# A change to a kernel

A Trainium2 kernel in Tile for eight cores. Each change is traced through the code before it is run; then its result is given, and at the end why.

## The inputs

From the reference program:

~~~python
kernel_name = 'mk_audio_tower_d1_tok_audfeat512_r4_913191'
~~~

The reference program's inputs, by name, type and shape, before any split over the cores:

~~~text
x: bfloat16 [16, 32, 750]
L0_tok_W_ve: bfloat16 [128, 32]
L0_tok_b_ve: bfloat16 [128]
L0_tok_W_lin: bfloat16 [128, 128]
L0_tok_b_lin: bfloat16 [128]
L0_attn_wq: bfloat16 [128, 128]
L0_attn_bq: bfloat16 [128]
L0_attn_wk: bfloat16 [128, 128]
L0_attn_bk: bfloat16 [128]
L0_attn_wv: bfloat16 [128, 128]
L0_attn_bv: bfloat16 [128]
L0_attn_wg: bfloat16 [128, 128]
L0_attn_bg: bfloat16 [128]
L0_ffn_Wr: bfloat16 [128, 8]
L0_ffn_W1: bfloat16 [8, 128, 512]
L0_ffn_b1: bfloat16 [8, 512]
L0_ffn_W2: bfloat16 [8, 512, 128]
L0_ffn_b2: bfloat16 [8, 128]
~~~

## The kernel

This version passes the check below.

~~~python
import numpy as np
import ml_dtypes
import concourse.bass as bass
from concourse import mybir
from concourse.libnrt import PhysicalAddress, logical_to_physical_core_id
from concourse.kernels.custom_comms.operand import get_peer_info
from concourse.kernels.custom_comms.mesh import tile_mesh_allgather_device, tile_mesh_alltoall_device
F32 = mybir.dt.float32
BF = mybir.dt.bfloat16
A = mybir.ActivationFunctionType
OP = mybir.AluOpType
X = mybir.AxisListType.X
GROUPS = [list(range(8))]
NB, T, E, H = 2, 750, 128, 8
C = 125
NCH = 6
NT = 12
CAP = 1024
SLOT = 64
def input_shard_spec():
    return {"x": (("core_a", "core_b", "hbm"), None, None)}
LIM = 11.5
GRID = [0.4, 1.1, 1.25, 1.35, 1.45, 1.6, 2.2]
COARSE, FINE = 1, 4
def _search_consts():
    e = np.array([-LIM] + GRID + [LIM])
    w = np.diff(e)
    steps = [(j + 1) * 8.0 ** -(k + 1) for k in range(COARSE + FINE) for j in range(7)]
    row = np.concatenate([GRID, w[:7], [-LIM], w[1:] - w[:-1], [w[0]], [CAP - 0.5] * 4, [2 * CAP - 1 - 8 * NT * C] * 3, [CAP - 0.5] * 7, steps])
    return np.tile(row, (128, 1)).astype(np.float32)
def _consts():
    gam = 1.0 - 2.0 ** (-5.0 - np.arange(H, dtype=np.float64))
    t = np.arange(T)
    hd = np.repeat(np.arange(H), 16)
    ga = gam[hd]
    qt = 0.25 * ga[:, None] ** (-t[None, :].astype(np.float64))
    vt = np.zeros((128, NCH, 128))
    for n in range(NCH):
        vt[:C, n] = 0.5 * ga[None, :] ** (n * C + np.arange(C)[:, None])
    eye = np.eye(128)
    u = np.full(128, 128.0 ** -0.5)
    w = u - eye[127]
    rot = eye - 2.0 * np.outer(w, w) / (w @ w)
    rot0 = rot.copy()
    rot0[127] = 0.0
    def split(m):
        hi = m.astype(ml_dtypes.bfloat16).astype(np.float64)
        return hi, m - hi
    r0h, r0l = split(rot0.T)
    rh, rl = split(rot)
    mask = np.zeros((128, C))
    mask[:C] = (np.arange(C)[:, None] >= np.arange(C)[None, :])
    incl = (np.arange(128)[:, None] <= np.arange(C)[None, :])
    iota = np.tile(np.repeat(np.arange(1, SLOT + 1), 2), (128, 1))
    bm = (hd[:, None] == hd[None, :]).astype(np.float64)
    eo = np.stack([hd % 2 == 0, hd % 2 == 1], axis=1)
    a = np.concatenate([eye, r0h, r0l, np.full((128, 128), 1.0 / 128), rh, rl, eo], axis=1)
    par = np.stack([np.arange(128) % 2 == 0, np.arange(128) % 2 == 1], axis=1)
    b = np.concatenate([mask, incl, np.ones((128, 128)), iota, bm, par], axis=1)
    bf = ml_dtypes.bfloat16
    return a.astype(bf), b.astype(bf), qt.astype(np.float32), vt.reshape(128, -1).astype(np.float32)
def kernel(tc, ins, outs):
    nc = tc.nc
    out = outs[0]
    v, s, p, g = nc.vector, nc.scalar, nc.tensor, nc.gpsimd
    ca_np, cb_np, qtab_np, vtab_np = _consts()
    d_ca = nc.inline_tensor(ca_np, name="c_a")
    d_cb = nc.inline_tensor(cb_np, name="c_b")
    sc_np = _search_consts()
    d_sc = nc.inline_tensor(sc_np, name="c_sc")
    d_qt = nc.inline_tensor(qtab_np, name="c_qt")
    d_vt = nc.inline_tensor(vtab_np, name="c_vt")
    d_one = nc.inline_tensor(np.ones((1, NB * T), ml_dtypes.bfloat16), name="c_one")
    d_zero = nc.inline_tensor(np.zeros((128, 384), ml_dtypes.bfloat16), name="c_zero")
    nosync = mybir.DependencyInfo(mybir.DependencyClass.NoSync, mybir.DependencyReason.DATA)
    def after(ins, prev, why):
        tc.add_manual_dep(ins.ins, prev.ins.name, nosync, reason=why)
    with tc.sbuf_pool(name="cst", bufs=1) as cp, tc.sbuf_pool(name="wk", bufs=2) as wp:
        def ct(shape, dt, name):
            return cp.tile(shape, dt, name=name)
        xs = ct([64, T], BF, "xs")
        nc.sync.dma_start(out=xs[:], in_=ins["x"].rearrange("b c t -> (b c) t"))
        ca = ct([128, ca_np.shape[1]], BF, "ca")
        nc.scalar.dma_start(out=ca[:], in_=d_ca[:, :])
        wn = ct([128, 5, 128], BF, "wn")
        names = ["L0_tok_W_lin", "L0_attn_wq", "L0_attn_wk", "L0_attn_wv", "L0_attn_wg"]
        nc.sync.dma_start(out=wn[:, 0, :], in_=ins[names[0]][:, :])
        wvez = ct([128, 2, 65], BF, "wvez")
        blz = ct([128, 65], BF, "blz")
        v.memset(wvez[:], 0.0)
        v.memset(blz[:], 0.0)
        for b in range(2):
            nc.sync.dma_start(out=wvez[:, b, 32 * b:32 * b + 32], in_=ins["L0_tok_W_ve"][:, :])
        bve = ct([128, 1], BF, "bve")
        nc.sync.dma_start(out=bve[:], in_=ins["L0_tok_b_ve"].rearrange("(p o) -> p o", o=1))
        wr = ct([128, 8], BF, "wr")
        nc.gpsimd.dma_start(out=wr[:], in_=ins["L0_ffn_Wr"][:, :])
        nc.gpsimd.dma_start(out=blz[:, 64:65], in_=ins["L0_tok_b_lin"].rearrange("(p o) -> p o", o=1))
        for i in range(1, 5):
            nc.sync.dma_start(out=wn[:, i, :], in_=ins[names[i]][:, :])
        wT = ct([128, 4, 128], BF, "wT")
        for i, k in enumerate(["L0_attn_bq", "L0_attn_bk", "L0_attn_bv", "L0_attn_bg"]):
            nc.gpsimd.dma_start(out=wT[127:128, i, :], in_=ins[k].rearrange("(o p) -> o p", o=1))
        xn = ct([128, 2, T], BF, "xn")
        nc.gpsimd.dma_start(out=xn[127:128].rearrange("p b t -> p (b t)"), in_=d_one[:, :])
        cb = ct([128, cb_np.shape[1]], BF, "cb")
        nc.scalar.dma_start(out=cb[:], in_=d_cb[:, :])
        qtab = ct([128, T], F32, "qtab")
        nc.scalar.dma_start(out=qtab[:], in_=d_qt[:, :])
        vtab = ct([128, NCH, 128], F32, "vtab")
        nc.sync.dma_start(out=vtab[:].rearrange("p a t -> p (a t)"), in_=d_vt[:, :])
        rows = ct([40, 128], BF, "rows")
        nc.gpsimd.dma_start(out=rows[0:32], in_=ins["L0_ffn_b1"].rearrange("e (k p) -> (e k) p", p=128))
        nc.gpsimd.dma_start(out=rows[32:40], in_=ins["L0_ffn_b2"][:, :])
        sc = ct([128, sc_np.shape[1]], F32, "sc")
        nc.gpsimd.dma_start(out=sc[:], in_=d_sc[:, :])
        w1 = ct([128, 8, 512], BF, "w1")
        w2 = ct([128, 8, 4, 128], BF, "w2")
        nc.sync.dma_start(out=w1[:], in_=ins["L0_ffn_W1"].rearrange("e d f -> d e f"))
        for e in range(0, 8, 4):
            nc.sync.dma_start(out=w2[:, e:e + 4].rearrange("p e k d -> p (e k) d"),
                              in_=ins["L0_ffn_W2"][e:e + 4].rearrange("e (k p) d -> p (e k) d", p=128))
        every = ct([128, 8, 4, 384], BF, "every")
        nc.sync.dma_start(out=every[:].rearrange("p r g d -> p (r g) d"), in_=d_zero[:, :].unsqueeze(1).to_broadcast([128, 32, 384]))
        every2 = nc.dram_tensor("every2", [128, 8, 4, 384], BF)
        identb = ca[:, 0:128]
        rot0h = ca[:, 128:256]
        rot0l = ca[:, 256:384]
        onesm = ca[:, 384:512]
        roth = ca[:, 512:640]
        rotl = ca[:, 640:768]
        eob = ca[:, 768:770]
        tri = cb[:, 0:C]
        incl = cb[:, C:2 * C]
        o = 2 * C
        oneb2 = cb[:, o:o + 128]
        oneb = cb[:, o:o + C]
        iota = cb[:, o + 128:o + 256]
        bmb = cb[:, o + 256:o + 384]
        parb = cb[:, o + 384:o + 386]
        eps = ct([128, 1], F32, "eps")
        tiny = ct([128, 1], F32, "tiny")
        dum = ct([128, 1], F32, "dum")
        sm = ct([64, T], F32, "sm")
        shl = ct([128, T], BF, "shl")
        smb = ct([65, T], BF, "smb")
        d = ct([64, T], F32, "d")
        nine = ct([64, T], F32, "nine")
        v.memset(eps[:], 1e-5)
        s.activation(dum[:], eps[:], A.Abs_reciprocal_sqrt)
        v.memset(d[:, 0:1], 0.0)
        v.memset(nine[:], 0.9)
        v.memset(smb[64:65, :], 20.0)
        g.memset(tiny[:], 1e-30)
        ini = ct([64, 1], F32, "ini")
        sf = ct([64, T], F32, "sf")
        sb = ct([64, T], F32, "sb")
        v.tensor_tensor(d[:, 1:T], xs[:, 1:T], xs[:, 0:T - 1], OP.subtract)
        v.tensor_scalar(ini[:], d[:, T - 1:T], 10.0, None, OP.mult)
        v.tensor_tensor_scan(sf[:], nine[:], d[:], 0.0, OP.mult, OP.add)
        scan_b = v.tensor_tensor_scan(sb[:, 375:][:, ::-1], nine[:, 375:], d[:, 375:][:, ::-1], ini[:], OP.mult, OP.add)
        v.tensor_tensor(smb[0:64, 375:], sf[:, 375:], sb[:, 375:], OP.add)
        v.tensor_tensor_scan(sb[:, :375][:, ::-1], nine[:, :375], d[:, :375][:, ::-1], sb[:, 375:376], OP.mult, OP.add)
        v.tensor_tensor(smb[0:64, :375], sf[:, :375], sb[:, :375], OP.add)
        wlth = ct([128, 256], BF, "wlth")
        wltl = ct([128, 128], BF, "wltl")
        w2f = ct([65, 2, 128], F32, "w2f")
        w2h = ct([128, 2, 128], BF, "w2h")
        w2l = ct([65, 2, 128], BF, "w2l")
        w2n = ct([65, 2, 128], BF, "w2n")
        wnT = ct([128, 512], BF, "wnT")
        wrc = ct([128, 8], F32, "wrc")
        wr9 = ct([128, 2, 9], BF, "wr9")
        wsq = ct([128, 8], F32, "wsq")
        wnrm = ct([128, 8], F32, "wnrm")
        wrs = ct([128, 8], F32, "wrs")
        onesf = ct([128, 128], F32, "onesf")
        identf = ct([128, 128], F32, "identf")
        eof = ct([128, 2], F32, "eof")
        b1f = ct([128, 8, 4], F32, "b1f")
        b2f = ct([128, 8], F32, "b2f")
        for b in range(2):
            s.copy(wvez[:, b, 64:65], bve[:])
        v.memset(onesf[:], 1.0)
        g.memset(wr9[:], 1.0 / 128)
        g.memset(wr9[:, 1, 8:9], 0.0)
        with tc.psum_pool(name="pw", bufs=1, reuse_waits="tile") as pp:
            pl = pp.tile([128, 256], F32, name="pl")
            pt = pp.tile([128, 4, 128], BF, name="pt")
            p2s = [pp.tile([65, 256], F32, name=f"p2{b}") for b in range(2)]
            pr = pp.tile([128, 16], F32, name="pr")
            p.matmul(pr[:, 0:8], lhsT=onesm, rhs=wr[:], start=True, stop=True, skip_group_check=True)
            v.tensor_tensor(wrc[:], wr[:], pr[:, 0:8], OP.subtract)
            g.tensor_copy(wr9[:, 0, 0:8], wrc[:])
            g.tensor_tensor(wr9[:, 1, 0:8], wrc[:], wr9[:, 0, 0:8], OP.subtract)
            v.tensor_tensor(wsq[:], wrc[:], wrc[:], OP.mult)
            p.matmul(pr[:, 8:16], lhsT=onesf[:], rhs=wsq[:], start=True, stop=True, skip_group_check=True)
            s.activation(wrs[:], pr[:, 8:16], A.Abs_reciprocal_sqrt, bias=tiny[:])
            v.tensor_tensor(wnrm[:], pr[:, 8:16], wrs[:], OP.mult)
            p.matmul(pl[:, 0:128], lhsT=wn[:, 0, :], rhs=identb, start=True, stop=True, skip_group_check=True)
            p.matmul(pl[:, 128:256], lhsT=wn[:, 0, :], rhs=rot0h, start=True, stop=False, skip_group_check=True)
            p.matmul(pl[:, 128:256], lhsT=wn[:, 0, :], rhs=rot0l, start=False, stop=True, skip_group_check=True)
            s.copy(wlth[:], pl[:])
            after(scan_b, v.tensor_tensor(wltl[:], pl[:, 128:256], wlth[:, 128:256], OP.subtract), "weights first")
            for b in range(2):
                p2 = p2s[b]
                p.matmul(p2[:, 0:256], lhsT=blz[:], rhs=ca[:, 0:256], start=True, stop=False, skip_group_check=True)
                p.matmul(p2[:, 128:256], lhsT=blz[:], rhs=rot0l, start=False, stop=False, skip_group_check=True)
                p.matmul(p2[:], lhsT=wvez[:, b, :], rhs=wlth[:], start=False, stop=False, skip_group_check=True)
                p.matmul(p2[:, 128:256], lhsT=wvez[:, b, :], rhs=wltl[:], start=False, stop=True, skip_group_check=True)
                s.mul(w2n[:, b, :], p2[:, 128:256], 0.05)
                s.mul(w2f[:, b, :], p2[:, 0:128], 0.05)
            for i in range(4):
                p.transpose(pt[:, i, :], wn[:, 1 + i, :], identb)
            s.copy(wnT[:].rearrange("p (i e) -> p i e", i=4), pt[:])
        qT = ct([128, 2, T], BF, "qT")
        kT = ct([128, 2, 2, T], BF, "kT")
        gt = ct([128, 2, T], F32, "gt")
        h1T = ct([128, 2, T], F32, "h1T")
        kk = ct([128, NCH, 2, 128], BF, "kk")
        vp = ct([128, NCH, 2, 8, 32], BF, "vp")
        h2T = ct([128, NT, C], BF, "h2T")
        S0 = ct([128, 2, 128], BF, "S0")
        g.memset(vp[:, 3:].rearrange("p n b h d -> p (n b h d)").bitcast(F32), 0.0)
        g.memset(S0[:], 0.0)
        g.tensor_copy(eof[:], eob)
        g.tensor_copy(identf[:], identb)
        g.memset(vp[:, :3].rearrange("p n b h d -> p (n b h d)").bitcast(F32), 0.0)
        for sl in (slice(375, T), slice(0, 375)):
            g.tensor_tensor(sm[:, sl], sf[:, sl], sb[:, sl], OP.add)
            g.tensor_copy(shl[0:64, sl], smb[0:64, sl])
            g.tensor_tensor(shl[64:128, sl], sm[:, sl], smb[0:64, sl], OP.subtract)
            if sl.start:
                g.tensor_copy(w2h[0:64], w2f[0:64])
                g.tensor_copy(w2h[64:128], w2f[0:64])
                g.tensor_tensor(w2l[0:64], w2f[0:64], w2h[0:64], OP.subtract)
                g.tensor_copy(w2l[64:65], w2f[64:65])
        with tc.psum_pool(name="pret", bufs=1, reuse_waits="tile") as pp:
            def bank(tag):
                return pp.tile([128, 512], F32, name=tag, bufs=2 if tag == "x" else 1)
            last = {}
            def chain(key, ins):
                if key in last:
                    after(ins, last[key], "bank order")
                last[key] = ins
            sqs, phs = {}, {}
            def norm_a(hf, b, tag):
                sl = slice(375 * hf, 375 * hf + 375)
                ph = phs[hf, b] = bank(tag)
                p.matmul(ph[:, 0:375], lhsT=w2n[:, b, :], rhs=smb[:, sl], start=True, stop=True)
                sq = sqs[hf, b] = wp.tile([128, 375], BF, name="sq")
                s.activation(sq[:], ph[:, 0:375], A.Square)
            def norm_b(hf, b, tag):
                sl = slice(375 * hf, 375 * hf + 375)
                pv = bank(tag)
                p.matmul(pv[:, 0:375], lhsT=onesm, rhs=sqs[hf, b][:], start=True, stop=True)
                rs = wp.tile([128, 375], F32, name="rs")
                last["rs"] = s.activation(rs[:], pv[:, 0:375], A.Abs_reciprocal_sqrt, bias=eps[:])
                v.tensor_tensor(xn[0:127, b, sl], phs[hf, b][0:127, 0:375], rs[0:127], OP.mult)
            def query(hf, b, tag="x"):
                sl = slice(375 * hf, 375 * hf + 375)
                def mm():
                    ps = bank(tag)
                    p.matmul(ps[:, 0:375], lhsT=wT[:, 0, :], rhs=xn[:, b, sl], start=True, stop=True)
                    return ps
                def ev(ps):
                    v.tensor_tensor(qT[:, b, sl], ps[:, 0:375], qtab[:, sl], OP.mult)
                return mm, ev
            def key(hf, b, tag="x"):
                sl = slice(375 * hf, 375 * hf + 375)
                def mm():
                    ps = bank(tag)
                    p.matmul(ps[:, 0:375], lhsT=wT[:, 1, :], rhs=xn[:, b, sl], start=True, stop=True)
                    return ps
                def ev(ps):
                    s.activation(kT[:, 0, b, sl], ps[:, 0:375], A.Copy, scale=eof[:, 0:1])
                    v.tensor_scalar(kT[:, 1, b, sl], ps[:, 0:375], eof[:, 1:2], None, OP.mult)
                return mm, ev
            def key_value(n, tag="x"):
                def mm():
                    pkv = bank(tag)[:].rearrange("p (b d) -> p b d", b=2)
                    for b in range(2):
                        p.matmul(pkv[:C, b], lhsT=xn[:, b, n * C:(n + 1) * C], rhs=wT[:, 1:3, :].rearrange("p a t -> p (a t)"), start=True, stop=True)
                    return pkv
                def ev(pkv):
                    if n > 0:
                        s.copy(kk[:C, n], pkv[:C, :, 0:128])
                    for e in range(2):
                        v.tensor_tensor(vp[:C, n, :, e::2, 16 * e:16 * e + 16],
                                        pkv[:C, :, 128:256].rearrange("p b (c e d) -> p e b c d", e=2, d=16)[:, e],
                                        vtab[:C, n:n + 1, :].rearrange("p o (c e d) -> p e o c d", e=2, d=16)[:, e].to_broadcast([C, 2, 4, 16]), OP.mult)
                return mm, ev
            def gate(hf, b, tag="x"):
                sl = slice(375 * hf, 375 * hf + 375)
                def mm():
                    pg = bank(tag)
                    p.matmul(pg[:, 0:375], lhsT=wT[:, 3, :], rhs=xn[:, b, sl], start=True, stop=True)
                    return pg
                def ev(pg):
                    th = wp.tile([128, 375], F32, name="th")
                    s.activation(th[:], pg[:, 0:375], A.Tanh, scale=0.5)
                    v.scalar_tensor_tensor(gt[:, b, sl], th[:], 1.0, pg[:, 0:375], OP.add, OP.mult)
                return mm, ev
            def residual(hf, b, tag="x"):
                sl = slice(375 * hf, 375 * hf + 375)
                def mm():
                    ps = bank(tag)
                    p.matmul(ps[:, 0:375], lhsT=w2h[:, b, :], rhs=shl[:, sl], start=True, stop=False)
                    p.matmul(ps[:, 0:375], lhsT=w2l[:, b, :], rhs=smb[:, sl], start=False, stop=True)
                    return ps
                def ev(ps):
                    s.copy(h1T[:, b, sl], ps[:, 0:375])
                return mm, ev
            def expert_biases():
                def mm():
                    pb = bank("x")[:].bitcast(BF)[:, 0:40]
                    p.transpose(pb, rows[:], identb[:40, :40])
                    return pb
                def ev(pb):
                    v.tensor_copy(b1f[:].rearrange("p e k -> p (e k)"), pb[:, 0:32])
                    v.tensor_copy(b2f[:], pb[:, 32:40])
                return mm, ev
            state = {6: S0}
            pss, sts, pos_, h2fs, rts = {}, {}, {}, {}, {}
            def scores(n):
                cs = slice(n * C, (n + 1) * C)
                pss[n] = [bank(f"ps{gi}")[:, 0:4 * C].rearrange("p (b e c) -> p b e c", b=2, e=2) for gi in range(4)]
                for b in range(2):
                    for eo in range(2):
                        for gi in range(4):
                            r = slice(32 * gi, 32 * gi + 32)
                            p.matmul(pss[n][gi][:C, b, eo], lhsT=kT[r, eo, b, cs], rhs=qT[r, b, cs], start=True, stop=True)
                sts[n] = [wp.tile([128, 2, 2, C], BF, name=f"sT{gi}") for gi in range(4)]
            def causal(n, gi):
                sT = sts[n][gi]
                sv, pv_ = sT[:C].rearrange("p a b c -> p (a b) c"), pss[n][gi][:C].rearrange("p a b c -> p (a b) c")
                if gi < 1:
                    v.tensor_tensor(sv, pv_, tri[:C].unsqueeze(1).to_broadcast([C, 4, C]), OP.mult)
                else:
                    s.copy(sv, pv_)
                    g.affine_select(sv, sv, pattern=[[0, 4], [-1, C]], compare_op=OP.is_ge, fill=0.0, base=0, channel_multiplier=1)
            def from_state(n, S):
                cs = slice(n * C, (n + 1) * C)
                po = pos_[n] = bank("po")[:, 0:2 * C].rearrange("p (b c) -> p b c", b=2)
                for b in range(2):
                    chain(("po", n), p.matmul(po[:, b], lhsT=S[:, b, :], rhs=qT[:, b, cs], start=(b == 0), stop=False, skip_group_check=True))
            def add_state(n):
                for b in range(2):
                    chain("kvplg", p.matmul(kvp[:, b, :], lhsT=kk[:C, n, b, :],
                                            rhs=vp[:C, n, b].rearrange("p (c e) d -> p c (e d)", e=2).rearrange("p c (a d) -> p c a d", d=16)[:, :, 0:4:3],
                                            start=(n == NCH - 1 and b == 0), stop=(n == 1), skip_group_check=True))
                S = wp.tile([128, 2, 128], BF, name="S")
                v.tensor_tensor(S[:], kvp, bmb.unsqueeze(1).to_broadcast([128, 2, 128]), OP.mult)
                return S
            def values(n):
                for b in range(2):
                    for eo in range(2):
                        for c in range(4):
                            chain(("po", n), p.matmul(pos_[n][32 * c:32 * c + 32, b], lhsT=vp[:C, n, b, 2 * c + eo, :], rhs=sts[n][c][:C, b, eo, :],
                                                      start=False, stop=(eo == 1), skip_group_check=True))
            def gated(n):
                cs = slice(n * C, (n + 1) * C)
                u = wp.tile([128, 2, C], F32, name="u")
                h2fs[n] = wp.tile([128, 2, C], F32, name="h2f")
                v.tensor_tensor(u[:], pos_[n], gt[:, :, cs], OP.mult)
                v.tensor_tensor(h2fs[n][:], u[:], h1T[:, :, cs], OP.add)
            def parts(n):
                h2f = h2fs[n]
                lo_ = wp.tile([128, 2, C], BF, name="lo_")
                sqh = wp.tile([128, 2, C], BF, name="sqh")
                hi = h2T[:].rearrange("p (b n) c -> p n b c", b=2)[:, n]
                s.copy(hi, h2f[:])
                s.activation(sqh[:], h2f[:], A.Square)
                g.tensor_tensor(lo_[:], h2f[:], hi, OP.subtract)
                rts[n] = (hi, lo_, sqh)
            def router(n):
                hi, lo_, sqh = rts[n]
                for b in range(2):
                    t = b * NCH + n
                    mm = [(hi[:, b], wr9[:, 0], 0, 9), (hi[:, b], wr9[:, 1], 0, 9), (lo_[:, b], wr9[:, 0], 0, 9), (sqh[:, b], onesm[:, 0:1], 9, 10)]
                    for q, (l, r, a0, a1) in enumerate(mm):
                        chain("kvplg", p.matmul(plg[:C, t, a0:a1], lhsT=l, rhs=r, start=False, stop=(q in (2, 3)), skip_group_check=True))
            def issue(units):
                return [(ev, mm()) for mm, ev in units]
            def drain(pending):
                for ev, ps in pending:
                    ev(ps)
            ET = mybir.EngineType
            with tc.manual_schedule(engines={ET.PE, ET.DVE, ET.Activation, ET.Pool}):
                norm_a(1, 0, "ps0")
                norm_a(1, 1, "ps2")
                norm_b(1, 0, "ps1")
                norm_b(1, 1, "ps3")
                pw = bank("po")
                p.matmul(pw[:], lhsT=roth, rhs=wnT[:], start=True, stop=False)
                p.matmul(pw[:], lhsT=rotl, rhs=wnT[:], start=False, stop=True)
                s.copy(wT[0:127].rearrange("p i e -> p (i e)"), pw[0:127])
                norm_a(0, 0, "x")
                norm_a(0, 1, "x")
                drain(issue([query(1, 0, "ps0"), key(1, 0, "ps1"), query(1, 1, "ps2"), key(1, 1, "ps3")]))
                norm_b(0, 0, "po")
                norm_b(0, 1, "kvplg")
                s.activation(dum[:], eps[:], A.Tanh)
                kvplg = bank("kvplg")
                kvp = kvplg[:, 0:256].rearrange("p (b d) -> p b d", b=2)
                plg = kvplg[:, 256:256 + 10 * NT].rearrange("p (t k) -> p t k", k=10)
                drain(issue([key_value(5), gate(1, 0, "ps0"), gate(1, 1, "ps1"), query(0, 0, "ps2"), key(0, 0, "ps3"), query(0, 1), key(0, 1, "po")]))
                late = issue([residual(1, 0), residual(1, 1), gate(0, 0, "po")])
                scores(5)
                drain(late)
                late = issue([gate(0, 1), residual(0, 0), residual(0, 1, "po")])
                for n in range(5, -1, -1):
                    for gi in range(4):
                        causal(n, gi)
                    if n == 5:
                        drain(late)
                    if n == 0:
                        s.activation(dum[:], eps[:], A.Abs_reciprocal_sqrt)
                    one = issue([key_value(n - 1)] if n > 0 else []) + issue([expert_biases()] if n == 2 else [])
                    if n < 5:
                        gated(n + 1)
                    if n > 0:
                        scores(n - 1)
                    if n < 4:
                        router(n + 2)
                    if n > 0:
                        state[n] = add_state(n)
                    drain(one)
                    if n < 5:
                        parts(n + 1)
                    from_state(n, state[n + 1])
                    values(n)
                gated(0)
                router(1)
                parts(0)
                router(0)
            lg = ct([128, 8, NT + 1], F32, "lg")
            lgl = lg[:C, :, 0:NT]
            mean = ct([128, NT], F32, "mean")
            var = ct([128, NT], F32, "var")
            rs2 = ct([128, NT], F32, "rs2")
            nmr = ct([128, NT], F32, "nmr")
            plt = plg.rearrange("p t k -> p k t")
            g.memset(lg[:], -1e30)
            g.tensor_copy(lg[:, :, NT:NT + 1], wnrm[:].unsqueeze(2))
            v.tensor_copy(mean[:C], plt[:C, 8])
            v.tensor_tensor(var[:C], mean[:C], mean[:C], OP.mult)
            v.tensor_tensor(var[:C], plt[:C, 9], var[:C], OP.subtract)
            s.activation(rs2[:C], var[:C], A.Abs_reciprocal_sqrt, bias=eps[:C])
            v.tensor_tensor(lgl, plt[:C, 0:8], rs2[:C].unsqueeze(1).to_broadcast([C, 8, NT]), OP.mult)
            v.scalar_tensor_tensor(nmr[:C], mean[:C], -1.0, rs2[:C], OP.mult, OP.mult)
        le = ct([128, 8, NT + 1], F32, "le")
        tile_mesh_alltoall_device(tc, le[:], lg[:], replica_groups=GROUPS)
        E_ = ct([128, NT, 8, 4], BF, "E_")
        rl = ct([128, 8, NT], F32, "rl")
        ev = E_[:C].rearrange("p t e q -> p q e t")
        g.tensor_copy(ev[:, 1], lgl)
        g.tensor_tensor(rl[:C], lgl, ev[:, 1], OP.subtract)
        g.tensor_copy(ev[:, 2], rl[:C])
        g.tensor_tensor(ev[:, 3], rl[:C], ev[:, 2], OP.subtract)
        lev = le[:C, :, 0:NT]
        nrm = le[:, 0, NT:NT + 1]
        lo = ct([128, 1], F32, "lo")
        wid = ct([128, 1], F32, "wid")
        th = ct([128, 7], F32, "th")
        nth = ct([128, 7], F32, "nth")
        nlo = ct([128, 1], F32, "nlo")
        cnt = ct([128, 7], BF, "cnt")
        pas = ct([128, 8], F32, "pas")
        pas2 = ct([128, 8], F32, "pas2")
        num = ct([128, 1], F32, "num")
        gs = ct([128, 16], F32, "gs")
        jst = ct([128, COARSE + FINE, 7], F32, "jst")
        res = ct([128, 2, 4], F32, "res")
        allr = ct([128, 2, 8, 4], F32, "allr")
        v.memset(res[:], 0.0)
        v.memset(pas[:], 1.0)
        cvec = sc[:, 23:30]
        P = ct([128, NT, 4, SLOT, 2], BF, "P")
        PT = ct([128, 4, NT, C], BF, "PT")
        XT = ct([128, 8, 4, SLOT], BF, "XT")
        YT = ct([128, 4, 4, SLOT, 2], BF, "YT")
        Y = ct([128, 4, 4, 128], BF, "Y")
        ob = ct([128, 4, 384], BF, "ob")
        v.memset(ob[:], 0.0)
        wt = ct([128, 8, NT], F32, "wt")
        mkb = ct([128, 8, 4, 3], BF, "mkb")
        cmb = ct([128, 8, 4, 3], BF, "cmb")
        posm = ct([128, NT, 8], F32, "posm")
        sE = ct([128, 4, 4, 2, 4], F32, "sE")
        lw = ct([128, 4, 8], F32, "lw")
        wv = ct([128, 4, 8], F32, "wv")
        cm = ct([128, 4, 8], F32, "cm")
        ws = ct([128, 4, 4], F32, "ws")
        posb = ct([128, NT, 8], BF, "posb")
        cmx = ct([128, 1], F32, "cmx")
        cmi = ct([128, 1], mybir.dt.int32, "cmi")
        with tc.psum_pool(name="pf", bufs=1) as pp, tc.sbuf_pool(name="hp", bufs=2) as hp:
            pq = pp.tile([128, 512], F32, name="pq")
            xf = ct([128, NT, 128], BF, "xf")
            def normalized():
                for t0 in range(0, NT, 4):
                    pxt = pp.tile([128, 512], F32, name="pg", bufs=3)[:].bitcast(BF).rearrange("p (g d) -> p g d", d=128)
                    for t in range(t0, t0 + 4):
                        p.transpose(pxt[:C, t - t0, :], h2T[:, t, :], identb)
                        if t % 2:
                            s.activation(xf[:C, t, :], pxt[:C, t - t0, :], A.Identity, scale=rs2[:C, t:t + 1], bias=nmr[:C, t:t + 1])
                        else:
                            v.tensor_scalar(xf[:C, t, :], pxt[:C, t - t0, :], mean[:C, t:t + 1], rs2[:C, t:t + 1], OP.subtract, OP.mult)
            def count(k, plan):
                for jj, c in enumerate(plan):
                  scr = hp.tile([128, 8, NT], BF, name="scr" + c)
                  with nc.allow_low_precision(reason="integers up to 96 are exact in bfloat16"):
                    if c == "s":
                        s.activation(scr[:C], lev, A.Sign, bias=nth[:C, jj:jj + 1], accum_out=cnt[:C, jj:jj + 1])
                    else:
                        (v if c == "v" else g).tensor_scalar(scr[:C], lev, th[:C, jj:jj + 1], None, OP.is_ge, OP.add, accum_out=cnt[:C, jj:jj + 1])
                pc = pq[:, 8 * (k % 2):8 * (k % 2) + 7]
                p.matmul(pc, lhsT=oneb2[:C], rhs=cnt[:C], start=True, stop=True, skip_group_check=True)
                return pc
            def uniform(k, plan):
                first = v.tensor_scalar(th[:], jst[:, k], lo[:], None, OP.add)
                if "s" in plan:
                    v.tensor_scalar(nth[:, 4:7], th[:, 4:7], -1.0, None, OP.mult)
                pc = count(k, plan)
                v.scalar_tensor_tensor(pas2[:, 0:7], pc, 1.0, sc[:, 23:30] if "s" in plan else sc[:, 30:37], OP.mult, OP.is_ge, accum_out=num[:])
                return first, v.scalar_tensor_tensor(lo[:], num[:], jst[:, k, 0:1], lo[:], OP.mult, OP.add)
            v.tensor_scalar(th[:], sc[:, 0:7], nrm, None, OP.mult)
            v.tensor_scalar(gs[:], sc[:, 7:23], nrm, None, OP.mult)
            v.tensor_scalar(nth[:], th[:], -1.0, None, OP.mult)
            pc = count(1, "vvvvsss")
            mx1 = ct([128, 1], F32, "mx1")
            m2 = ct([1, 1], F32, "m2")
            nm = ct([128, 1], F32, "nm")
            ex = ct([128, 8, NT], F32, "ex")
            es = ct([128, 1], F32, "es")
            v.tensor_reduce(mx1[:C], lev, mybir.AxisListType.XY, OP.max)
            p.transpose(pq[0:1, 256:256 + C], mx1[:C, :], identf[:C, :C])
            v.tensor_tensor(pas[:, 0:7], pc, cvec, OP.is_ge)
            v.scalar_tensor_tensor(pas2[:], pas[:], 1.0, gs[:, 8:16], OP.mult, OP.mult, accum_out=wid[:])
            v.scalar_tensor_tensor(pas2[:], pas[:], 1.0, gs[:, 0:8], OP.mult, OP.mult, accum_out=lo[:])
            v.tensor_scalar(jst[:].rearrange("p k j -> p (k j)"), sc[:, 37:], wid[:], None, OP.mult)
            for k in range(COARSE):
                uniform(k, "vvvvsss")
            v.tensor_reduce(m2[:], pq[0:1, 256:256 + C], X, OP.max)
            p.matmul(pq[:, 400:401], lhsT=onesf[0:1, :], rhs=m2[:], start=True, stop=True, skip_group_check=True)
            v.tensor_copy(res[:, 0, 1:2], pq[:, 400:401])
            v.tensor_scalar(nm[:], res[:, 0, 1:2], -1.0, None, OP.mult)
            s.activation(ex[:C], lev, A.Exp, bias=nm[:C], accum_out=es[:C])
            p.matmul(pq[:, 402:403], lhsT=onesf[:C, :], rhs=es[:C], start=True, stop=True, skip_group_check=True)
            v.reciprocal(res[:, 0, 2:3], pq[:, 402:403])
            v.tensor_copy(res[:, 0, 0:1], lo[:])
            tile_mesh_allgather_device(tc, allr[:, 0], res[:, 0], "R p f -> S p R f", replica_groups=GROUPS)
            early = uniform(COARSE, "vvvvsss")[1]
            v.tensor_tensor(wt[:C], lgl, allr[:C, 0, :, 1:2].to_broadcast([C, 8, NT]), OP.subtract)
            ex_ins = s.activation(wt[:C], wt[:C], A.Exp)
            v.tensor_tensor(ev[:, 0], wt[:C], allr[:C, 0, :, 2:3].to_broadcast([C, 8, NT]), OP.mult)
            normalized()
            v.memset(cmb[:C, :, :, 0:1], 0.0)
            mkv = mkb[:C].rearrange("p e g i -> p e (g i)")
            after(s.activation(dum[:], eps[:], A.Gelu), ex_ins, "one table switch")
            mk_ins = v.tensor_tensor(mkv, lgl, allr[:C, 0, :, 0:1].to_broadcast([C, 8, NT]), OP.is_ge)
            after(mk_ins, early, "a round in the exchange's shadow")
            v.tensor_copy(cmb[:C, :, :, 1:2], mkb[:C, :, :, 0:1])
            v.tensor_tensor(cmb[:C, :, :, 2:3], mkb[:C, :, :, 0:1], mkb[:C, :, :, 1:2], OP.add)
            def positions(ps):
                p.matmul(ps[:C], lhsT=incl[:C], rhs=mkb[:C].rearrange("p e g i -> p (e g i)"), start=True, stop=False, skip_group_check=True)
                p.matmul(ps[:C], lhsT=oneb[:C], rhs=cmb[:C].rearrange("p e g i -> p (e g i)"), start=False, stop=True, skip_group_check=True)
                return ps[:C].rearrange("p (e t) -> p e t", e=8)
            v.tensor_tensor(posb[:C].rearrange("p t e -> p e t"), positions(pq[:, 128:224]), mkv, OP.mult)
            pcn = pq[0:1, 224:256].rearrange("p (e g) -> p e g", e=8)
            p.matmul(pcn, lhsT=oneb[:C, 0:1], rhs=cmb[:C, :, :, 2], start=True, stop=False, skip_group_check=True)
            p.matmul(pcn, lhsT=oneb[:C, 0:1], rhs=mkb[:C, :, :, 2], start=False, stop=True, skip_group_check=True)
            v.tensor_reduce(res[0:1, 1, 1:2], pcn, mybir.AxisListType.XY, OP.max)
            def pairs(x, t):
                return x[:C, t, :].rearrange("p (j o e) -> p j o e", o=1, e=2).to_broadcast([C, 4, SLOT, 2])
            def gather(pp):
                for gr in range(4):
                    pg = pp.tile([128, 512], F32, name="pg", bufs=3)
                    for i in range(3):
                        t = gr * 3 + i
                        last["P"] = v.tensor_tensor(P[:C, t], iota[:C].rearrange("p (o c e) -> p o c e", o=1, e=2).to_broadcast([C, 4, SLOT, 2]),
                                        pairs(posb, t), OP.is_equal)
                        p.matmul(pg[:], lhsT=xf[:C, t, :], rhs=P[:C, t].rearrange("p j c e -> p (j c e)"), start=(i == 0), stop=(i == 2))
                    s.copy(XT[:, :, gr, :].rearrange("p (j e) c -> p j e c", e=2), pg[:].rearrange("p (j c e) -> p j e c", j=4, e=2))
            def rounds(first, pp, hp):
                pE = pp.tile([128, 512], F32, name="pg", bufs=3)[:, 0:384].rearrange("p (i g j k) -> p i g j k", i=3, g=4, j=4)
                def spread(t):
                    ppt = pp.tile([128, 512], F32, name="pg", bufs=3)[:].bitcast(BF).rearrange("p (g d) -> p g d", d=128)
                    for j in range(4):
                        p.transpose(ppt[:, j, :C], P[:C, t, j].rearrange("p c e -> p (c e)"), identb[:C, :C])
                    v.tensor_copy(PT[:, :, t, :], ppt[:, 0:4, :C])
                    for j in range(4):
                        p.matmul(pE[:, t % 3, t // 3, j, :], lhsT=P[:C, t, j].rearrange("p c e -> p (c e)"),
                                 rhs=E_[:C, t, 2 * j:2 * j + 2, :].rearrange("p e q -> p (e q)"), start=True, stop=True, skip_group_check=True)
                def slot_data():
                    v.tensor_reduce(sE[:].rearrange("p g j e q -> p (g j e q)"), pE.rearrange("p i g j k -> p (g j k) i"), X, OP.add)
                    sv = sE[:].rearrange("p g j e q -> p q g (j e)")
                    g.tensor_tensor(lw[:], sv[:, 1], sv[:, 2], OP.add)
                    g.tensor_tensor(lw[:], lw[:], sv[:, 3], OP.add)
                    g.tensor_tensor(wv[:].rearrange("p g (j e) -> p (g j) e", e=2), sE[:, :, :, :, 0].rearrange("p g j e -> p (g j) e"),
                                    parb.unsqueeze(1).to_broadcast([128, 16, 2]), OP.mult)
                def weights():
                    v.tensor_tensor(cm[:], lw[:], allr[:, 1, :, 0:1].rearrange("p e o -> p o e").to_broadcast([128, 4, 8]), OP.is_ge)
                    v.tensor_tensor(cm[:], cm[:], wv[:], OP.mult)
                    cv = cm[:].rearrange("p g (j e) -> p e g j", e=2)
                    last["ws"] = v.tensor_tensor(ws[:], cv[:, 0], cv[:, 1], OP.add)
                def expert(e):
                    hh = hp.tile([128, 4, 256], BF, name="hh")
                    xe = XT[:, e].rearrange("p g c -> p (g c)")
                    for k in range(4):
                        if k % 2 == 0:
                            pu = pp.tile([128, 2, 256], F32, name="pu", bufs=2)
                        p.matmul(pu[:, k % 2], lhsT=w1[:, e, k * 128:(k + 1) * 128], rhs=xe, start=True, stop=True)
                        s.activation(hh[:, k, :], pu[:, k % 2], A.Gelu, bias=b1f[:, e, k:k + 1])
                    py = pp.tile([128, 256], F32, name="py")
                    for k in range(4):
                        p.matmul(py[:], lhsT=w2[:, e, k, :], rhs=hh[:, k, :], start=(k == 0), stop=(k == 3))
                    j = e // 2
                    yt = v.tensor_scalar(YT[:, j, :, :, e % 2], py[:].rearrange("p (g c) -> p g c", g=4), b2f[:, e:e + 1], None, OP.add)
                    if first and e >= 4:
                        after(yt, last["ws"], "weights before the last experts")
                def scaled(j):
                    if j % 2 == 0:
                        last["pyt"] = pp.tile([128, 512], F32, name="pyt")
                    pyt = last["pyt"][:].bitcast(BF).rearrange("p (j g d) -> p j g d", j=2, d=128)[:, j % 2]
                    for gr in range(4):
                        p.transpose(pyt[:, gr, :], YT[:, j, gr].rearrange("p c e -> p (c e)"), identb)
                    v.tensor_tensor(Y[:, :, j, :], pyt[:, 0:4], ws[:, :, j:j + 1].to_broadcast([128, 4, 128]), OP.mult)
                def combine(acc, j):
                    for gr in range(4):
                        for jj in range(3):
                            chain(("acc", gr), p.matmul(acc[gr][:C, 128 * jj:128 * jj + 128], lhsT=PT[:, j, 3 * gr:3 * gr + 3, :].rearrange("p t c -> p (t c)")[:, jj::3],
                                                        rhs=Y[:, gr, j, :], start=(j == 0 and jj == 0 and not first), stop=(j == 3), skip_group_check=True))
                for e in range(4):
                    expert(e)
                    for t in range(3 * e, 3 * e + 3):
                        spread(t)
                slot_data()
                weights()
                scaled(0)
                scaled(1)
                expert(4)
                expert(5)
                scaled(2)
                expert(6)
                expert(7)
                scaled(3)
                acc = [pp.tile([128, 512], F32, name="pq" if gr == 3 else "pg", bufs=1 if gr == 3 else 3) for gr in range(4)]
                if first:
                    for gr in range(4):
                        for jj in range(3):
                            chain(("acc", gr), p.matmul(acc[gr][:C, 128 * jj:128 * jj + 128], lhsT=h2T[:, 3 * gr:3 * gr + 3, :].rearrange("p t c -> p (t c)")[:, jj::3],
                                                        rhs=identb, start=(jj == 0), stop=False, skip_group_check=True))
                for j in range(4):
                    combine(acc, j)
                for gr in range(4):
                    if first:
                        (s.copy if gr % 2 else v.tensor_copy)(ob[:C, gr, :], acc[gr][:C, 0:384])
                    else:
                        v.tensor_tensor(ob[:C, gr, :], ob[:C, gr, :], acc[gr][:C, 0:384], OP.add)
            gather(pp)
            for k in range(COARSE + 1, COARSE + FINE):
                head, _ = uniform(k, "vvvvsss" if k < COARSE + 2 else "vvvvvvv")
                after(head, last["P"], "dispatch first")
            v.tensor_copy(res[:, 1, 0:1], lo[:])
            tile_mesh_allgather_device(tc, allr[:, 1], res[:, 1], "R p f -> S p R f", replica_groups=GROUPS)
            rounds(True, pp, hp)
            v.tensor_reduce(cmi[0:1], allr[0:1, 1, :, 1], X, OP.max)
        def store(gr, source):
            o = out.rearrange("(r b) (h p q) d -> b h p r (q d)", b=2, h=2, q=3)[gr // 2, gr % 2]
            nc.scalar.dma_start(out=o[:, 0], in_=ob[:C, gr])
            nc.sync.dma_start(out=o[:, 1:8], in_=source[:C, 1:8, gr])
        def send(cc, target, sems):
            for arm in tc.SwitchCoreId([mybir.EngineType.Pool], n=128):
                r = arm.logical % 8
                if r:
                    q = get_peer_info(arm.pa, PhysicalAddress.from_phys(logical_to_physical_core_id(arm.logical - r)))
                    for gr in range(4):
                        cc.remote_dma(target[:C, r, gr], ob[:C, gr], remote_sem=sems[gr], pid=q.peer_pid,
                                      routing_id=q.peer_routing_id, dma_engine_mask=q.peer_dma_mask)
                else:
                    for gr in range(4):
                        cc.wait_inc(sems[gr], 80, acquire=[target[:, :, gr]])
            for gr in range(4):
                store(gr, target)
        with tc.collective(replica_groups=GROUPS, shared_outs=[every[:], every2[:]], sems=8) as cc:
            cc.wait_entry_barrier(synchronizes=[every[:], every2[:]])
            send(cc, every, cc.sems[0:4])
            most = nc.values_load(cmi[0:1, 0:1], min_val=0, max_val=3 * C)
            with tc.If(most > SLOT):
                with tc.psum_pool(name="po2", bufs=1) as pp, tc.sbuf_pool(name="hp2", bufs=2) as hp:
                    v.tensor_tensor(posm[:C].rearrange("p t e -> p e t"), positions(pp.tile([128, 512], F32, name="pq")[:, 0:96]), mkv, OP.mult)
                    for r in range(1, -(-3 * C // SLOT)):
                        v.tensor_scalar(posb[:C], posm[:C], -float(SLOT * r), None, OP.add)
                        gather(pp)
                        rounds(False, pp, hp)
                send(cc, every2, cc.sems[4:8])
~~~

## The check

Each version is built for the chip and then run in the instruction-level simulator with its race detector on. The run must end, and the outputs must be finite and agree with the reference within bounds. A version can fail by a data race, a semaphore race, a deadlock, NaN or inf, wrong values, a read of memory that it has not written, or a refusal by the build. The simulator fills memory that was never written with NaN and refuses most reads of bytes that still belong to an earlier tile. Tile gives a tile its slot at its first write; tiles of one tag take their slots in the order in which the code first writes them, while other ready work may be reordered; a deadlock over slots is found when the kernel is built.

## Change 1, to the kernel above

~~~diff
--- before.py
+++ after.py
@@ -549,7 +549,7 @@
             s.activation(ex[:C], lev, A.Exp, bias=nm[:C], accum_out=es[:C])
             p.matmul(pq[:, 402:403], lhsT=onesf[:C, :], rhs=es[:C], start=True, stop=True, skip_group_check=True)
             v.reciprocal(res[:, 0, 2:3], pq[:, 402:403])
-            v.tensor_copy(res[:, 0, 0:1], lo[:])
+            v.tensor_scalar(res[:, 0, 0:1], lo[:], -3.0, None, OP.add)
             tile_mesh_allgather_device(tc, allr[:, 0], res[:, 0], "R p f -> S p R f", replica_groups=GROUPS)
             early = uniform(COARSE, "vvvvsss")[1]
             v.tensor_tensor(wt[:C], lgl, allr[:C, 0, :, 1:2].to_broadcast([C, 8, NT]), OP.subtract)
~~~

### Trace

1. The single hunk replaces `v.tensor_copy(res[:, 0, 0:1], lo[:])` with `v.tensor_scalar(res[:, 0, 0:1], lo[:], -3.0, None, OP.add)`. It touches column 0 of `res[:, 0]`, a [128, 1] float32 slice. Tiles, pools, PSUM banks and semaphores are unchanged.

2. Is the operation legal? Input `lo` and output `res` are both float32 in SBUF, and the scalar is an immediate. The form matches `v.tensor_scalar(posb[:C], posm[:C], -float(SLOT * r), None, OP.add)`. `lo` was written by `uniform(0, ...)`, and the `early` round updates it later, a write-after-read on one engine that Tile tracks exactly as it did for the copy. Legality is settled.

3. Who reads the lowered value? After the allgather, `allr[:C, 0, :, 0:1]` is read only by `mk_ins`, which forms `mkv` from `lgl >= ...`. `lo` itself is not lowered, so `early` and the fine rounds still search from the true bracket. The final threshold is sent through `res[:, 1, 0:1]`, and `weights()` compares `lw` with `allr[:, 1, :, 0:1]`. The mask only nominates candidates, so a lower one nominates a superset and the extras get weight 0.

4. How many candidates are there? With 12000 tokens and a capacity of 1024, about 32 per expert and group of 375 are expected. If a router column has norm near 1, the threshold moves from about 1.4 to about -1.6 and admits roughly 95 percent, some 355 per group. A smaller norm admits up to 375. Both exceed `SLOT` = 64.

5. Does round 0 stay consistent? `posb` is bf16 and `iota` runs from 1 to 64. Positions 1..64 are exact; larger ones round only above 256 and never fall back into 1..64. Masked entries are 0 and match nothing. Round 0 therefore handles exactly the first 64 candidates of each group.

6. Are the rest handled? `pcn` sums `cmb[..., 2]` (first two tiles) and `mkb[..., 2]`, giving the group count. `cmi` takes the maximum over all eight cores' gathered values, so every core takes the same branch of `tc.If(most > SLOT)`. The value is at most 375, inside `max_val=3 * C`.

7. Fallback loop: `range(1, -(-375 // 64))` is r = 1..5. Trip 1 maps positions 65..128 to 1..64; trip 3 maps 193..256; trip 5 maps 321..384, covering 375. `posm` is float32, so subtraction precedes rounding and hits are exact. Masked positions become negative. `mkb` and `cmb` are not rewritten after the first use, so `positions` repeats properly.

8. PSUM in the fallback: tags `pq` 1, `pg` 3, `pu` 2, `py` 1 and `pyt` 1 make eight banks. With `first` false, `start` is true only at j = 0, jj = 0, and one start clears the bank's bits; later column groups overwrite first and then add, as the Trainium skill's PSUM page says. `ob` then gains `acc`. The residual is added only with `first`, so it is not doubled. These instructions were built before the change too; only the runtime branch is new.

9. Does the second send race the first? It uses `cc.sems[4:8]` and `every2`, so the waits for 80 are separate. `ob` is rewritten while the first remote DMAs may still read it; the printed code leaves that ordering to Tile and the collective helper, whose internals are not shown. The output is stored again after the first store, a tracked write-after-write.

10. Are all bytes of `every2` written? `every` is zeroed from `d_zero`, while `every2` is not. On core 0, slots 1..7 arrive from seven peers and `wait_inc(..., acquire=[target[:, :, gr]])` precedes `store`. On cores 1..7, `store(gr, every2)` copies never-written DRAM into their own `out`. Their first stores copy zeros from slots 1..7, so those outputs cannot be the full answer; this suggests that only core 0's result is compared. Whether the copy itself is refused or its NaN noticed is not decided by the printed lines.

11. Weighing: the arithmetic is a superset selection with an exact later threshold, and the fallback covers every position. The riskiest new access is the peers' read of `every2`; on core 0 the `wait_inc` closes it, on the others only the apparent lack of a comparison does. The forecast leans to a pass, with NaN from `every2` as the main alternative.

Verdict before the run: it passes the check (chance of passing: 60 in 100).

### Result

The version produced NaN or inf.

~~~text
concourse.bass_interp.WorkerFailure: Worker process crashed during simulation: 2 (exit code 1), 3 (exit code 1), 4 (exit code 1), 5 (exit code 1), 6 (exit code 1), 7 (exit code 1), 8 (exit code 1)
Worker 2 raised bass_rust.NonfiniteError: every2 has 336000 nan elements, 100%
(The other workers' errors are in this exception's `raised`, and on stderr.)
~~~

## Trying a fix

Step 10 found this fault. In `store`, `in_=source[:C, 1:8, gr]` with `every2` reads 125 * 7 * 384 = 336000 elements, the message's count and its 100%. Workers 2 to 8 match cores 1..7, which nobody sends to. A repair must fill `every2` before `cc.wait_entry_barrier`.

~~~diff
--- before.py
+++ after.py
@@ -124,4 +124,5 @@
         nc.sync.dma_start(out=every[:].rearrange("p r g d -> p (r g) d"), in_=d_zero[:, :].unsqueeze(1).to_broadcast([128, 32, 384]))
         every2 = nc.dram_tensor("every2", [128, 8, 4, 384], BF)
+        nc.sync.dma_start(out=every2[:], in_=every[:])
         identb = ca[:, 0:128]
         rot0h = ca[:, 128:256]
~~~

The new DMA copies the zeros of `every` into all of `every2`. The barrier already names both buffers, so no peer's second send should land before its receiver's fill; cores 1..7 then store zeros as in their first store. No tile is added. Remaining risks are the tracking of a plain DRAM tensor, the reuse of `ob` during sends, and bf16 rounding of `ob` over five fallback trips. The arithmetic otherwise holds, so a pass is likely. Chance of passing: 82 in 100.

The patched version passed the check.

The pass confirms that zeros copied into `every2` before the barrier cure the unwritten read; the patched version was not run on a chip. The change is kept whole. The price is one full copy of `every` on every core, even where `tc.If(most > SLOT)` is not taken. "A repair must fill `every2`" is too strong: a `store` of `every2` confined to the receiving core would also remove the read.

## Why change 1 failed

The deciding rule is the checker's: memory that was never written holds NaN, and a DMA that reads it as bfloat16, as this `store` does, fails a version. In the passing kernel the branch `tc.If(most > SLOT)` evidently stayed untaken on these inputs, so the second `store` never ran.

On a chip only the checker objects: cores 1..7 would copy leftover bytes over output rows that already held only zeros; not run.

The trace in hindsight. Step 10 reached the exact place: "On cores 1..7, `store(gr, every2)` copies never-written DRAM into their own `out`." It then left the refusal undecided. The printed check decides it, and whether only core 0's output is compared does not matter, because the read fails before any comparison. Step 11 let "the apparent lack of a comparison" close the read on cores 1..7, which it cannot do, and forecast a pass.

The unwritten read of step 10 and the counts above `SLOT` of step 4 gave the full path before the run. The threshold shift made the branch run, but its arithmetic was not at fault: the patched version keeps it and passes. Step 9's doubt about rewriting `ob` concerns lines that the patched version also has, and the check reported no race there.

To carry over. When a change makes a formerly idle runtime branch run, check on every core, not just the receiver, who writes each buffer that branch reads. A buffer filled only by peers, but read also on cores that receive nothing, needs an initial fill there or a read guarded to the cores that receive.
